# Transformer block with causal attention gated by a quantized feed-forward branch

A Trainium2 kernel in raw Bass, and a series of changes to it. Each change is traced through the code, then its result is given.

The kernel runs four batches: batch 0, a hardware loop over batches 1 and 2, and batch 3, with one instruction stream per engine and explicit semaphores. In each batch SP moves data through scratch DRAM, PE does the projections, scores and value products, ACT does tanh, exp and copies out of PSUM, Pool makes low halves and causal masks, and DVE does layer norm, row maxima and the gates. Projection and score operands are split into a high and a low float32r half and multiplied in three products. Buffers are shared: `stage` overlays `act` and `xn`, and `zbuf` first holds the raw down weights as `raw_d`. Sixteen heads are handled in four groups of ten score slots, and the next batch's norm and query/key projections start during groups 2 and 3 of the current one.

## The inputs

The reference program's inputs, by name, type and shape:

~~~text
L0_attn_x: float32 [4, 512, 256]
L0_attn_Wq: float32 [256, 256]
L0_attn_Wk: float32 [256, 256]
L0_attn_Wv: float32 [256, 256]
L0_attn_Wo: float32 [256, 256]
L0_ffn_wq_gate: int32 [704, 256]
L0_ffn_s_gate: float32 [704]
L0_ffn_wq_up: int32 [704, 256]
L0_ffn_s_up: float32 [704]
L0_ffn_wq_down: int32 [256, 704]
L0_ffn_s_down: float32 [256]
~~~

## The kernel

This version passes the check below.

~~~python
from contextlib import ExitStack
import concourse.bass as bass
from concourse import mybir
ALU = mybir.AluOpType
ACT = mybir.ActivationFunctionType
F32 = mybir.dt.float32
F32R = mybir.dt.float32r
BF16 = mybir.dt.bfloat16
I32 = mybir.dt.int32
P = 128
B, T, D = 4, 512, 256
NH, HD = 16, 16
HID = 704
KD = D // P
TT = T // P
HT = -(-HID // P)
HIDP = HT * P
GH = 4
NG = NH // GH
HH = NH // 2
UNITS = GH * TT
SLOTS = 10
RC = T // HD
Z_TILES = (0, 3)
ROWC = 3 * HD
EPS = 1e-5
ZERO_POINT = 128.0
SCALE = float(HD) ** -0.5
NEG = -1e38
LOWEST = -3e38
MAGIC = float(0x5F3759DF)
NEWTON = 4
LN_STEPS = 2 * TT + 3 + 3 * NEWTON
SM0, SM1, ST0, ST1, BZ, GA, GB, MI = range(8)
MAX_RING = ((SM0, SM1, ST0, ST1), (SM0, SM1, GA))
ST_RING = (GB, ST0, ST1)
QK_BANKS = (GA, SM0, GA, SM1)
QK_SLOTS = (2, 4, 6, 8)
TILE_SLOTS = {m: [divmod(4 * (m - 1) + q, SLOTS) for q in range(4)] for m in range(1, HT)}
def max_bank(g, k):
    ring = MAX_RING[g // 2]
    return ring[(SLOTS * g + k) % 4] if g < 2 else ring[k % 3]
def slot_blocks(k):
    if k < GH:
        return [(k, 0, 0)]
    if k < 2 * GH:
        return [(k - GH, 1, 0), (k - GH, 3, 3 * P)]
    return [(2 * (k - 2 * GH), 2, 0), (2 * (k - 2 * GH) + 1, 2, 2 * P)]
SLOT_OF = {(a, j): (k, c) for k in range(SLOTS) for a, j, c in slot_blocks(k)}
def max_blocks(k):
    return [(a, TT - 1 - j, c) for a, j, c in slot_blocks(k)]
def build(nc, x, wqkvT, woT, wgT, wuT, wdT, sg, su, sd, out):
    with ExitStack() as ctx:
        def sb(name, shape, dt=F32):
            return ctx.enter_context(nc.sbuf_tensor(name, shape, dt))
        def sem(name):
            return ctx.enter_context(nc.semaphore(name))
        ps = ctx.enter_context(nc.psum_tensor("ps", [P, 8, 512], F32))
        qp = sb("qp", [P, NH, T], F32R)
        kp = sb("kp", [P, NH, T], F32R)
        pt = sb("pt", [P, SLOTS, T])
        vt = sb("vt", [P, TT, NH, HD + 1])
        xin = sb("xin", [P, TT, D])
        xh = sb("xh", [P, KD, T], F32R)
        xl = sb("xl", [P, KD, T], F32R)
        wh = sb("wh", [P, KD, 3 * D], F32R)
        wl = sb("wl", [P, KD, 3 * D], F32R)
        woh = sb("woh", [P, KD, D], F32R)
        wol = sb("wol", [P, KD, D], F32R)
        guh = sb("guh", [P, 2, KD, HIDP], F32R)
        gul = sb("gul", [P, 2, KD, HIDP], F32R)
        wdh = sb("wdh", [P, HT, D], F32R)
        wdl = sb("wdl", [P, HT, D], F32R)
        hh = sb("hh", [P, HT, T], F32R)
        hl = sb("hl", [P, HT, T], F32R)
        xn = sb("xn", [P, TT, D])
        zbuf = sb("zbuf", [P, 3, T])
        zs = zbuf[:, 0, :]
        zc = zbuf[:, 1, :]
        lc = zbuf[:, 2, :]
        rl = sb("rl", [P, RC])
        zh = sb("zh", [P, 2, T], F32R)
        zl = sb("zl", [P, 2, T], F32R)
        act = sb("act", [P, 2, T])
        u = sb("u", [P, TT, D])
        fth = sb("fth", [P, D])
        tri = sb("tri", [P, T], BF16)
        ident = sb("ident", [P, P])
        sdb = sb("sdb", [P, D])
        cn = sb("cn", [P, P])
        ctr = sb("ctr", [32, P], F32R)
        mx = sb("mx", [P, UNITS])
        stats = sb("stats", [P, TT, 6])
        mv = sb("mv", [P, TT, 2])
        nw = sb("nw", [P, 4, TT])
        nwi = sb("nwi", [P, 2, TT], I32)
        sgt = sb("sgt", [P, 3, HT])
        hsg = sb("hsg", [P, HT])
        qk_dram = nc.dram_tensor("qk_scratch", [2, 2, HH, 2, HD, T], F32, kind="Internal").ap()
        z_dram = nc.dram_tensor("z_scratch", [NG, P, T], F32, kind="Internal").ap()
        rl_dram = nc.dram_tensor("rl_scratch", [2, HH, T], F32, kind="Internal").ap()
        zero_dram = nc.dram_tensor("zero_scratch", [2, HH, T], F32, kind="Internal").ap()
        x_loaded = sem("x_loaded")
        wqkv_loaded, wo_loaded, gu_loaded, wd_loaded = map(
            sem, ("wqkv_loaded", "wo_loaded", "gu_loaded", "wd_loaded"))
        sc_loaded, sd_loaded, zero_stored = map(sem, ("sc_loaded", "sd_loaded", "zero_stored"))
        qk_stored = [sem(f"qk_stored_{c}") for c in range(4)]
        pack_loaded = [sem("pack_loaded_a"), sem("pack_loaded_b")]
        c_loaded = sem("c_loaded")
        z_stored = sem("z_stored")
        l_loaded = [sem("l_loaded_a"), sem("l_loaded_b")]
        rl_stored = sem("rl_stored")
        z_loaded = [sem("z_loaded_a"), sem("z_loaded_b")]
        res_loaded, out_stored = sem("res_loaded"), sem("out_stored")
        consts, pool_step, gu_float, wd_float = map(sem, ("consts", "pool_step", "gu_float", "wd_float"))
        qp_zero, kp_zero, dve_const = map(sem, ("qp_zero", "kp_zero", "dve_const"))
        kp_ones = [sem("kp_ones_a"), sem("kp_ones_b")]
        hi_done, lo_done, sc_step = map(sem, ("hi_done", "lo_done", "sc_step"))
        ln_step, xn_done, xt_ready, xhi_done, xlo_done = map(
            sem, ("ln_step", "xn_done", "xt_ready", "xhi_done", "xlo_done"))
        qk_ready, qhi_done, qlo_done, v_ready, v_done = map(
            sem, ("qk_ready", "qhi_done", "qlo_done", "v_ready", "v_done"))
        gu_ready, tanh_done, gate_done, h_done, hhi_done, hlo_done = map(
            sem, ("gu_ready", "tanh_done", "gate_done", "h_done", "hhi_done", "hlo_done"))
        f_ready, f_done, fth_done, u_done = map(sem, ("f_ready", "f_done", "fth_done", "u_done"))
        sm_ready, max_done, cn_done, ct_ready, ct_copied = map(
            sem, ("sm_ready", "max_done", "cn_done", "ct_ready", "ct_copied"))
        st_ready, exp_done, mask_done, pv_done, z_copied = map(
            sem, ("st_ready", "exp_done", "mask_done", "pv_done", "z_copied"))
        rl_done, zn_done, zhi_done, o_ready, o_used, out_done = map(
            sem, ("rl_done", "zn_done", "zhi_done", "o_ready", "o_used", "out_done"))
        zlo_done = [sem("zlo_done_a"), sem("zlo_done_b")]
        stage = [act[:], xn[:].rearrange("p i d -> p (i d)").rearrange("p (s n) -> p s n", s=2)] * 2
        flat = pt[:].rearrange("p s n -> p (s n)")
        n_qkv, n_o, n_gu = KD * 3 * D, KD * D, 2 * KD * HIDP
        raw_qkv = flat[:, 0:n_qkv]
        raw_o = flat[:, n_qkv:n_qkv + n_o]
        raw_gu = flat[:, n_qkv + n_o:n_qkv + n_o + n_gu]
        raw_d = zbuf[:].rearrange("p a n -> p (a n)")
        def first(b):
            return isinstance(b, int) and b == 0
        def last(b):
            return isinstance(b, int) and b == B - 1
        def carry(engine, register):
            engine.reg_alu(register, register, 1, ALU.bitwise_or)
        block = ctx.enter_context(nc.Block())
        @block.sync
        def _(sp):
            sp.dma_start(xin[:], x[0].rearrange("(i p) d -> p i d", p=P)).then_inc(x_loaded, 16)
            sp.dma_start(raw_qkv.rearrange("p (k n) -> p k n", k=KD),
                         wqkvT.rearrange("(k p) n -> p k n", p=P)).then_inc(wqkv_loaded, 16)
            g4 = raw_gu.bitcast(I32).rearrange("p (w k n) -> p w k n", w=2, k=KD)
            sp.dma_start(g4[:, 0], wgT.rearrange("(k p) n -> p k n", p=P)).then_inc(gu_loaded, 16)
            sp.dma_start(g4[:, 1], wuT.rearrange("(k p) n -> p k n", p=P)).then_inc(gu_loaded, 16)
            sp.dma_start(raw_o.rearrange("p (k n) -> p k n", k=KD),
                         woT.rearrange("(k p) n -> p k n", p=P)).then_inc(wo_loaded, 16)
            sp.dma_start(sgt[:, 0, :], sg).then_inc(sc_loaded, 16)
            sp.dma_start(sgt[:, 1, :], su).then_inc(sc_loaded, 16)
            sp.dma_start(sdb[:], sd.rearrange("(a d) -> a d", a=1).to_broadcast([P, D])).then_inc(sd_loaded, 16)
            sp.dma_start(raw_d.bitcast(I32).rearrange("p (m n) -> p m n", m=HT),
                         wdT.rearrange("(m p) n -> p m n", p=P)).then_inc(wd_loaded, 16)
            sp.wait_ge(qp_zero, 1)
            sp.dma_start(zero_dram, qp[64:66, 0:HH, :].bitcast(F32)).then_inc(zero_stored, 16)
            sp.wait_ge(dve_const, 1)
            sp.wait_ge(zero_stored, 16)
            def k_ones(half):
                sp.wait_ge(qp_zero, half + 1)
                sp.wait_ge(kp_zero, half + 1)
                sp.dma_start(kp[ROWC:ROWC + 2, HH * half:HH * (half + 1), :].bitcast(F32),
                             u[0:HH, :, :]).then_inc(kp_ones[half], 16)
            def store_z(b, g):
                sp.wait_ge(z_copied, NG * b + g + 1)
                sp.dma_start(z_dram[g], zs).then_inc(z_stored, 16)
            def z_in_scratch(b, g):
                sp.wait_ge(z_stored, 16 * (NG * b + g + 1))
            def load_z(b, g):
                half, part = g // 2, 64 * (g % 2)
                if g == 0 and not first(b):
                    sp.wait_ge(zlo_done[1], b)
                if g == 2:
                    sp.wait_ge(zlo_done[0], b + 1)
                rows = z_dram[g].rearrange("(a r) n -> a r n", a=GH)
                sp.dma_start(zbuf[part:part + 64, 1, :], rows[:, 0:HD, :]).then_inc(z_loaded[half], 16)
            def load_sums(b, half):
                if half == 1:
                    sp.wait_ge(rl_stored, 16 * (2 * b + 1))
                elif not first(b):
                    sp.wait_ge(rl_stored, 32 * b)
                sums = z_dram[2 * half:2 * half + 2].rearrange("g (a r) (d c) -> (g a) r d c", a=GH, c=RC)
                sp.dma_start(rl[:], sums[:, HD, :, :]).then_inc(l_loaded[half], 16)
            def rl_trip(b, half):
                sp.wait_ge(rl_done, 2 * b + half + 1)
                sp.dma_start(rl_dram[half], rl[:]).then_inc(rl_stored, 16)
                sp.wait_ge(rl_stored, 16 * (2 * b + half + 1))
                sp.dma_start(lc, rl_dram[half].rearrange("h (o n) -> h o n", o=1).to_broadcast([HH, HD, T])
                             ).then_inc(z_loaded[half], 16)
            def c_rows(b, g):
                sp.wait_ge(ct_copied, NG * b + g + 1)
                sp.dma_start(qp[ROWC:ROWC + 2, GH * g:GH * (g + 1), :].bitcast(F32),
                             ctr[:].bitcast(F32)).then_inc(c_loaded, 16)
            def store_out(b, p):
                sp.wait_ge(out_done, 2 * b + p + 1)
                sp.dma_start(out[b].rearrange("(i p) d -> p i d", p=P)[:, 2 * p:2 * p + 2, :],
                             xin[:, 2 * p:2 * p + 2, :]).then_inc(out_stored, 16)
            def stack(b, half):
                heads = slice(HH * half, HH * (half + 1))
                if first(b):
                    k_ones(half)
                for w, buf, both, again in ((0, qp, 0, 2 * HD), (1, kp, HD, 0)):
                    sp.wait_ge(qk_stored[2 * half + w], 32 * (b + 1))
                    sp.dma_start(buf[both:both + 2 * HD, heads, :].bitcast(F32),
                                 qk_dram[w, half].rearrange("h s d n -> (s d) h n")).then_inc(pack_loaded[half], 16)
                    sp.dma_start(buf[again:again + HD, heads, :].bitcast(F32),
                                 qk_dram[w, half, :, 0].rearrange("h d n -> d h n")).then_inc(pack_loaded[half], 16)
                    if w == 0:
                        sp.dma_start(qp[ROWC:ROWC + 2, heads, :].bitcast(F32), zero_dram).then_inc(pack_loaded[half], 16)
            def batch(b):
                if not first(b):
                    store_z(b - 1, 3)
                    z_in_scratch(b - 1, 3)
                    load_sums(b - 1, 1)
                stack(b, 1)
                if not first(b):
                    load_z(b - 1, 2)
                    load_z(b - 1, 3)
                    rl_trip(b - 1, 1)
                c_rows(b, 0)
                if first(b):
                    sp.wait_ge(xn_done, TT)
                else:
                    store_out(b - 1, 0)
                    store_out(b - 1, 1)
                    sp.wait_ge(out_stored, 32 * b)
                sp.dma_start(xin[:], x[B - 1 if last(b) else b + 1].rearrange("(i p) d -> p i d", p=P)
                             ).then_inc(x_loaded, 16)
                c_rows(b, 1)
                c_rows(b, 2)
                store_z(b, 0)
                z_in_scratch(b, 0)
                load_z(b, 0)
                c_rows(b, 3)
                store_z(b, 1)
                z_in_scratch(b, 1)
                load_z(b, 1)
                load_sums(b, 0)
                if not last(b):
                    sp.wait_ge(xn_done, TT * (b + 2))
                    sp.dma_start(xin[:], x[b].rearrange("(i p) d -> p i d", p=P)).then_inc(res_loaded, 16)
                rl_trip(b, 0)
                if not last(b):
                    stack(b + 1, 0)
                store_z(b, 2)
            stack(0, 0)
            batch(0)
            with sp.Fori(1, B - 1) as b:
                batch(b)
            batch(B - 1)
            store_z(B - 1, 3)
            z_in_scratch(B - 1, 3)
            load_sums(B - 1, 1)
            load_z(B - 1, 2)
            load_z(B - 1, 3)
            rl_trip(B - 1, 1)
            store_out(B - 1, 0)
            store_out(B - 1, 1)
            sp.wait_ge(out_stored, 32 * B)
        @block.tensor
        def _(pe):
            def split3(dst, lh, ll, rh, rl, start, stop):
                nc.tensor.matmul(dst, lh, rh, start=start, stop=False)
                nc.tensor.matmul(dst, lh, rl, start=False, stop=False)
                return nc.tensor.matmul(dst, ll, rh, start=False, stop=stop)
            def transpose_x(b):
                pe.wait_ge(xn_done, TT * (b + 1))
                if not first(b):
                    pe.wait_ge(max_done, NG * SLOTS * b)
                for k in range(KD):
                    for i in range(TT):
                        last = nc.tensor.transpose(ps[:, SM0 + k, i * P:(i + 1) * P],
                                                   xn[:, i, k * P:(k + 1) * P], ident[:])
                    last.then_inc(xt_ready, 1)
            def project_qk(b, c):
                if c == 0:
                    pe.wait_ge(xlo_done, KD * (b + 1))
                    if first(b):
                        pe.wait_ge(hi_done, 1)
                        pe.wait_ge(lo_done, 1)
                if c == 2:
                    pe.wait_ge(qlo_done, 4 * b + 1)
                col = (c % 2) * D + (c // 2) * P
                for k in range(KD):
                    mm = split3(ps[:, QK_BANKS[c], :], wh[:, k, col:col + P], wl[:, k, col:col + P],
                                xh[:, k, :], xl[:, k, :], k == 0, k == KD - 1)
                mm.then_inc(qk_ready, 1)
            def project_v(b):
                for n in range(2):
                    for i in (2 * n, 2 * n + 1):
                        for k in range(KD):
                            rows = slice(i * P, (i + 1) * P)
                            dst = ps[:, ST0 + n, (i % 2) * D:(i % 2 + 1) * D]
                            last = split3(dst, xh[:, k, rows], xl[:, k, rows], wh[:, k, 2 * D:], wl[:, k, 2 * D:],
                                          k == 0, k == KD - 1)
                    last.then_inc(v_ready, 1)
            def gate_up(b, m, between=None):
                banks = (GA, GB) if m % 2 == 0 else (MI, BZ)
                if m == 0 and first(b):
                    pe.wait_ge(hi_done, 4)
                    pe.wait_ge(lo_done, 4)
                if m == 0:
                    pe.wait_ge(qlo_done, 4 * b + 3)
                if m == 1 and not first(b):
                    pe.wait_ge(f_done, TT * b)
                if m >= 2:
                    pe.wait_ge(h_done, HT * b + m - 1)
                cols = slice(m * P, (m + 1) * P)
                for w in range(2):
                    if w == 1 and m == 0 and not first(b):
                        pe.wait_ge(exp_done, NG * SLOTS * b)
                    if w == 1 and m == 1 and not first(b):
                        pe.wait_ge(z_copied, NG * b)
                    if w == 1 and m == HT - 1:
                        pe.wait_ge(ct_copied, NG * b + 1)
                    for k in range(KD):
                        last = split3(ps[:, banks[w], :], guh[:, w, k, cols], gul[:, w, k, cols],
                                      xh[:, k, :], xl[:, k, :], k == 0, k == KD - 1)
                        if between and (w, k) != (1, 1):
                            between(2 * w + k)
                last.then_inc(gu_ready, 1)
                if between:
                    between(3)
            def maxima_slot(b, g, k):
                if k == 0 and g % 2 == 0:
                    pe.wait_ge(pack_loaded[g // 2], 16 * 5 * (b + 1))
                if k == 0 and first(b) and g % 2 == 0:
                    pe.wait_ge(kp_ones[g // 2], 16)
                n = SLOTS * g + k
                if g == 0 and k == 1:
                    pe.wait_ge(qlo_done, 4 * b + 4)
                if g == 0 and k == 2:
                    pe.wait_ge(v_done, 2 * b + 2)
                if g == 1 and k in (6, 7) and not first(b):
                    pe.wait_ge(o_used, 2 * (b - 1) + k - 5)
                if g == 2 and k == 2:
                    pe.wait_ge(h_done, HT * b + 5)
                depth = len(MAX_RING[g // 2])
                if g < 2 and n >= depth:
                    pe.wait_ge(max_done, NG * SLOTS * b + n - depth + 1)
                if g >= 2 and (g, k) != (2, 2):
                    before = {0: (g - 1, 6 if g == 2 else 9), 1: (g - 1, 7 if g == 2 else 7), 2: (g - 1, 8)}
                    pg, pk = before[k] if k < depth else (g, k - depth)
                    pe.wait_ge(max_done, NG * SLOTS * b + SLOTS * pg + pk + 1)
                for a, i, c in max_blocks(k):
                    h, w = GH * g + a, (i + 1) * P
                    last = nc.tensor.matmul(ps[:, max_bank(g, k), c:c + w], qp[:, h, i * P:(i + 1) * P],
                                            kp[:, h, 0:w], start=True, stop=True)
                last.then_inc(sm_ready, 1)
            def transpose_c(b, g):
                pe.wait_ge(cn_done, 2 * (NG * b + g + 1))
                if g < 2:
                    pe.wait_ge(h_done, HT * b + (4 if g == 0 else HT))
                else:
                    pe.wait_ge(f_done, TT * b + g - 1)
                dst = ps[:, BZ, 0:P] if g == 0 else ps[:, MI, 0:P]
                nc.tensor.transpose(dst, cn[:], ident[:]).then_inc(ct_ready, 1)
            def project_out(b, over_maxima=True):
                for half in range(2):
                    pe.wait_ge(zlo_done[half], b + 1)
                if over_maxima:
                    pe.wait_ge(max_done, NG * SLOTS * (b + 1) + 14)
                for n in range(2):
                    for i in (2 * n, 2 * n + 1):
                        rows = slice(i * P, (i + 1) * P)
                        for k in range(2):
                            dst = ps[:, SM0 + n, (i % 2) * D:(i % 2 + 1) * D]
                            last = split3(dst, zh[:, k, rows], zl[:, k, rows], woh[:, k, :], wol[:, k, :],
                                          k == 0, k == 1)
                    last.then_inc(o_ready, 1)
            def scores_slot(b, g, k):
                if k == 0:
                    pe.wait_ge(c_loaded, 16 * (NG * b + g + 1))
                n = SLOTS * g + k
                if n == 0:
                    pe.wait_ge(h_done, HT * b + 5)
                elif n < 3:
                    pe.wait_ge(max_done, NG * SLOTS * b + 2 * SLOTS - 2 + n)
                else:
                    pe.wait_ge(exp_done, NG * SLOTS * b + n - 2)
                blocks = slot_blocks(k)
                for a, j, c in blocks:
                    h = GH * g + a
                    last = nc.tensor.matmul(ps[:, ST_RING[n % 3], c:c + T - j * P], kp[:, h, j * P:(j + 1) * P],
                                            qp[:, h, j * P:], start=True, stop=True)
                last.then_inc(st_ready, 1)
            def values(b, g, js, stage):
                if js[0] == 0 and g == 0:
                    pe.wait_ge(h_done, HT * (b + 1))
                elif js[0] == 0:
                    pe.wait_ge(z_copied, NG * b + g)
                pe.wait_ge(mask_done, SLOTS * (NG * b + g) + (4, 8, 10)[stage])
                for j in js:
                    for a in range(GH):
                        k, c = SLOT_OF[a, j]
                        last = nc.tensor.matmul(ps[32 * a:32 * a + HD + 1, BZ, j * P:],
                                                vt[:, j, GH * g + a, :], pt[:, k, c:c + T - j * P],
                                                start=(j == 0), stop=(j == 2))
                last.then_inc(pv_done, 1)
            def project_down(b, i, ms):
                if ms[0] == 0 and i == 0:
                    pe.wait_ge(hlo_done, HT * (b + 1))
                    if first(b):
                        pe.wait_ge(hi_done, 5)
                        pe.wait_ge(lo_done, 5)
                elif ms[0] == 0:
                    pe.wait_ge(f_done, TT * b + i)
                if ms[0] == 0 and i + 1 < NG:
                    pe.wait_ge(ct_copied, NG * b + i + 2)
                rows = slice(i * P, (i + 1) * P)
                for m in ms:
                    mm = split3(ps[:, MI, 0:D], hh[:, m, rows], hl[:, m, rows], wdh[:, m, :], wdl[:, m, :],
                                m == 0, m == HT - 1)
                if ms[-1] == HT - 1:
                    mm.then_inc(f_ready, 1)
            def batch(b):
                def last_values(q):
                    if q == 0:
                        values(b - 1, 3, (1, 3), 1)
                    if q == 1:
                        values(b - 1, 3, (2,), 2)
                gate_up(b, 0, None if first(b) else last_values)
                project_v(b)
                for m in range(1, HT):
                    gate_up(b, m, lambda q: maxima_slot(b, *TILE_SLOTS[m][q]))
                    if m == HT - 2:
                        if not first(b):
                            project_out(b - 1)
                        transpose_c(b, 0)
                for g in range(NG):
                    for k in range(SLOTS):
                        scores_slot(b, g, k)
                        if g + 2 < NG:
                            maxima_slot(b, g + 2, k)
                        if g and k == 1:
                            values(b, g - 1, (1, 3), 1)
                        if k == 2 and g + 1 < NG:
                            transpose_c(b, g + 1)
                        if g < 3 and k >= 4:
                            project_down(b, g, (k - 4,))
                        if g == 3 and k < 3:
                            project_down(b, g, (2 * k, 2 * k + 1))
                        if g and k == 4:
                            values(b, g - 1, (2,), 2)
                        if not last(b) and g == 3 and k in QK_SLOTS:
                            project_qk(b + 1, QK_SLOTS.index(k))
                    values(b, g, (0,), 0)
                    if g == 2 and not last(b):
                        transpose_x(b + 1)
            pe.wait_ge(consts, 2)
            transpose_x(0)
            for c in range(4):
                project_qk(0, c)
            batch(0)
            with pe.Fori(1, B - 1) as b:
                batch(b)
            batch(B - 1)
            values(B - 1, 3, (1, 3), 1)
            values(B - 1, 3, (2,), 2)
            project_out(B - 1, over_maxima=False)
        @block.scalar
        def _(act_e):
            act_e.wait_ge(wqkv_loaded, 16)
            nc.scalar.copy(wh[:].rearrange("p k n -> p (k n)"), raw_qkv).then_inc(hi_done, 1)
            def split_gu_hi():
                for w in range(2):
                    act_e.wait_ge(gu_float, w + 1)
                    nc.scalar.copy(guh[:, w].rearrange("p k n -> p (k n)"),
                                   raw_gu[:, w * KD * HIDP:(w + 1) * KD * HIDP]).then_inc(hi_done, 1)
            def split_x(b):
                for k in range(KD):
                    act_e.wait_ge(xt_ready, KD * b + k + 1)
                    if k == 0 and not first(b):
                        act_e.wait_ge(v_ready, 2 * b)
                        act_e.wait_ge(gu_ready, HT * b)
                    nc.scalar.copy(xh[:, k, :], ps[:, SM0 + k, :]).then_inc(xhi_done, 1)
            def chunk_hi(b, c):
                act_e.wait_ge(qk_ready, 4 * b + c + 1)
                if c < 2 and not first(b):
                    act_e.wait_ge(pack_loaded[0], 80 * b)
                    act_e.wait_ge(pack_loaded[1], 80 * b)
                if c == 0 and not first(b):
                    act_e.wait_ge(hlo_done, HT * b)
                if c == 1:
                    act_e.wait_ge(xt_ready, KD * (b + 1))
                if c >= 2:
                    act_e.wait_ge(qk_stored[c - 2], 32 * (b + 1))
                nc.scalar.copy(stage[c][:, 0, :].bitcast(F32R), ps[:, QK_BANKS[c], :]).then_inc(qhi_done, 1)
            def store_qk(b, c):
                act_e.wait_ge(qlo_done, 4 * b + c + 1)
                for s in range(2):
                    act_e.dma_start(qk_dram[c % 2, c // 2, :, s], stage[c][:, s, :]).then_inc(qk_stored[c], 16)
            def hidden_hi(b, m):
                act_e.wait_ge(h_done, HT * b + m + 1)
                if m == 0 and not first(b):
                    act_e.wait_ge(f_ready, TT * b)
                nc.scalar.copy(hh[:, m, :], act[:, m % 2, :]).then_inc(hhi_done, 1)
            def z_hi(b, half):
                act_e.wait_ge(zn_done, 2 * b + half + 1)
                if half == 0 and not first(b):
                    act_e.wait_ge(o_ready, 2 * b)
                nc.scalar.copy(zh[:, half, :], zc).then_inc(zhi_done, 1)
            def copy_c(b, g):
                n = NG * b + g + 1
                act_e.wait_ge(ct_ready, n)
                if g or not first(b):
                    act_e.wait_ge(c_loaded, 16 * (n - 1))
                src = ps[0:32, BZ, 0:P] if g == 0 else ps[0:32, MI, 0:P]
                nc.scalar.copy(ctr[:], src).then_inc(ct_copied, 1)
            def copy_z(b, g):
                act_e.wait_ge(pv_done, 3 * (NG * b + g + 1))
                if g or not first(b):
                    act_e.wait_ge(z_stored, 16 * (NG * b + g))
                nc.scalar.copy(zs, ps[:, BZ, :]).then_inc(z_copied, 1)
            def ffn_tanh(b, i):
                act_e.wait_ge(f_done, TT * b + i + 1)
                if i or not first(b):
                    act_e.wait_ge(u_done, TT * b + i)
                nc.scalar.activation(fth[:], u[:, i, :], ACT.Tanh, scale=0.5).then_inc(fth_done, 1)
            def batch(b):
                if not first(b):
                    ffn_tanh(b - 1, TT - 1)
                    copy_z(b - 1, NG - 1)
                for m in range(HT):
                    if m == 1:
                        for n in range(2):
                            act_e.wait_ge(v_ready, 2 * b + n + 1)
                            nc.scalar.copy(vt[:, 2 * n:2 * n + 2, :, 0:HD],
                                           ps[:, ST0 + n, :].rearrange("p (i h d) -> p i h d", i=2, d=HD)
                                           ).then_inc(v_done, 1)
                    if m == HT - 1:
                        copy_c(b, 0)
                    act_e.wait_ge(gu_ready, HT * b + m + 1)
                    if m >= 2:
                        act_e.wait_ge(hlo_done, HT * b + m - 1)
                    if m == 0:
                        act_e.wait_ge(qk_stored[2], 32 * (b + 1))
                    if m == 0 and first(b):
                        act_e.wait_ge(sc_step, 1)
                    gbank = GA if m % 2 == 0 else MI
                    nc.scalar.activation(act[:, m % 2, :], ps[:, gbank, :], ACT.Tanh,
                                         scale=hsg[:, m:m + 1]).then_inc(tanh_done, 1)
                    if m in Z_TILES and not first(b):
                        z_hi(b - 1, Z_TILES.index(m))
                    hidden_hi(b, m)
                if first(b):
                    act_e.wait_ge(wd_float, 1)
                    nc.scalar.copy(wdh[:].rearrange("p m n -> p (m n)"), raw_d).then_inc(hi_done, 1)
                    act_e.wait_ge(lo_done, 5)
                for g in range(NG):
                    for k in range(SLOTS):
                        act_e.wait_ge(st_ready, SLOTS * (NG * b + g) + k + 1)
                        if k in (0, 4, 8) and not (first(b) and g == 0):
                            act_e.wait_ge(pv_done, 3 * (NG * b + g) - 2 + k // 4)
                        nc.scalar.activation(pt[:, k, :], ps[:, ST_RING[(SLOTS * g + k) % 3], :], ACT.Exp,
                                             scale=SCALE).then_inc(exp_done, 1)
                        if k == 1 and g:
                            ffn_tanh(b, g - 1)
                        if k == 2 and g + 1 < NG:
                            copy_c(b, g + 1)
                        if k == 6 and g:
                            copy_z(b, g - 1)
                        if g == 3 and not last(b):
                            if k == 0:
                                split_x(b + 1)
                            if k in (3, 5, 7, 9):
                                chunk_hi(b + 1, (k - 3) // 2)
                            if k in (5, 7, 9):
                                store_qk(b + 1, (k - 5) // 2)
                if not last(b):
                    store_qk(b + 1, 3)
            split_x(0)
            act_e.wait_ge(wo_loaded, 16)
            nc.scalar.copy(woh[:].rearrange("p k n -> p (k n)"), raw_o).then_inc(hi_done, 1)
            for c in range(4):
                if c == 2:
                    split_gu_hi()
                chunk_hi(0, c)
                if c:
                    store_qk(0, c - 1)
            store_qk(0, 3)
            batch(0)
            with act_e.Fori(1, B - 1) as b:
                batch(b)
            batch(B - 1)
            ffn_tanh(B - 1, TT - 1)
            copy_z(B - 1, NG - 1)
            z_hi(B - 1, 0)
            z_hi(B - 1, 1)
        @block.gpsimd
        def _(pool):
            spare = pool.alloc_register("pool_spare")
            pool.reg_mov(spare, 1)
            nc.gpsimd.memset(ident[:], 0.0).then_inc(pool_step, 1)
            nc.gpsimd.memset(tri[:], 0.0).then_inc(pool_step, 1)
            pool.wait_ge(pool_step, 2)
            nc.gpsimd.affine_select(out=ident[:], in_=ident[:], compare_op=ALU.not_equal, fill=1.0, base=0,
                                    pattern=[[-1, P]], channel_multiplier=1).then_inc(consts, 1)
            nc.gpsimd.affine_select(out=tri[:, T - P:], in_=tri[:, T - P:], compare_op=ALU.is_ge, fill=NEG,
                                    base=0, pattern=[[-1, P]], channel_multiplier=1).then_inc(consts, 1)
            pool.wait_ge(consts, 2)
            for half in range(2):
                heads = slice(HH * half, HH * (half + 1))
                nc.gpsimd.memset(qp[:, heads, :].bitcast(F32), 0.0).then_inc(qp_zero, 1)
                nc.gpsimd.memset(kp[:, heads, :].bitcast(F32), 0.0).then_inc(kp_zero, 1)
                if half == 0:
                    for w in range(2):
                        pool.wait_ge(gu_loaded, 32)
                        part = raw_gu[:, w * KD * HIDP:(w + 1) * KD * HIDP]
                        nc.gpsimd.tensor_scalar(part, part.bitcast(I32), -ZERO_POINT, 1.0,
                                                ALU.add, ALU.mult).then_inc(gu_float, 1)
            pool.wait_ge(qp_zero, 2)
            pool.wait_ge(kp_zero, 2)
            pool.wait_ge(gu_float, 2)
            def split_z(b, half):
                n = 2 * b + half
                pool.wait_ge(zhi_done, n + 1)
                nc.gpsimd.tensor_tensor(zl[:, half, :], zc, zh[:, half, :].bitcast(F32),
                                        ALU.subtract).then_inc(zlo_done[half], 1)
            def batch(b):
                for m in range(HT):
                    if m in Z_TILES and not first(b):
                        split_z(b - 1, Z_TILES.index(m))
                    pool.wait_ge(hhi_done, HT * b + m + 1)
                    nc.gpsimd.tensor_tensor(hl[:, m, :], act[:, m % 2, :], hh[:, m, :].bitcast(F32),
                                            ALU.subtract).then_inc(hlo_done, 1)
                if first(b):
                    pool.wait_ge(wd_loaded, 16)
                    nc.gpsimd.tensor_scalar(raw_d, raw_d.bitcast(I32), -ZERO_POINT, 1.0, ALU.add, ALU.mult).then_inc(wd_float, 1)
                for g in range(NG):
                    for k in range(SLOTS):
                        pool.wait_ge(exp_done, SLOTS * (NG * b + g) + k + 1)
                        blocks = pt[:, k, :].rearrange("p (a c) -> p a c", c=P)
                        step = (4, 3, 2)[k // GH]
                        diag = blocks[:, 0:4:step, :] if k >= GH else blocks[:, 0:1, :]
                        carry(pool, spare)
                        nc.gpsimd.affine_select(out=diag, in_=diag, compare_op=ALU.is_ge, fill=0.0, base=0,
                                                pattern=[[0, diag.shape[1]], [1, P]],
                                                channel_multiplier=-1).then_inc(mask_done, 1)
            batch(0)
            with pool.Fori(1, B - 1) as b:
                batch(b)
            batch(B - 1)
            split_z(B - 1, 0)
            split_z(B - 1, 1)
            pool.wait_ge(consts, spare)
        @block.vector
        def _(dve):
            spare = dve.alloc_register("dve_spare")
            dve.reg_mov(spare, 1)
            nc.vector.memset(u[0:HD, :, :], 1.0).then_inc(dve_const, 1)
            nc.vector.memset(vt[:, :, :, HD:HD + 1], 1.0).then_inc(dve_const, 1)
            nc.vector.memset(cn[:], 0.0).then_inc(dve_const, 1)
            def newton(b):
                s = [LN_STEPS * b]
                def step(ins, wait=True):
                    s[0] = s[0] + 1
                    ins.then_inc(ln_step, 1)
                    if wait:
                        dve.wait_ge(ln_step, s[0])
                dve.wait_ge(x_loaded, 16 * (b + 1))
                if not first(b):
                    dve.wait_ge(qk_stored[3], 32 * b)
                for i in range(TT):
                    step(nc.vector.bn_stats(stats[:, i, :], xin[:, i, :]), i == TT - 1)
                carry(dve, spare)
                for i in range(TT):
                    step(nc.vector.bn_aggr(mv[:, i, :], stats[:, i, :]), i == TT - 1)
                v, y, t = nw[:, 0, :], nw[:, 1, :], nw[:, 2, :]
                step(nc.vector.tensor_scalar(v, mv[:, :, 1], EPS, None, ALU.add))
                step(nc.vector.tensor_scalar(nwi[:, 0, :], v.bitcast(I32), 1, None, ALU.logical_shift_right))
                step(nc.vector.tensor_scalar(y.bitcast(I32), nwi[:, 0, :], -1.0, MAGIC, ALU.mult, ALU.add))
                for _ in range(NEWTON):
                    step(nc.vector.tensor_tensor(t, y, y, ALU.mult))
                    step(nc.vector.scalar_tensor_tensor(t, t, -0.5, v, ALU.mult, ALU.mult))
                    step(nc.vector.scalar_tensor_tensor(y, t, 1.5, y, ALU.add, ALU.mult))
                for i in range(TT):
                    nc.vector.tensor_scalar(xn[:, i, :], xin[:, i, :], mv[:, i, 0:1], nw[:, 1, i:i + 1],
                                            ALU.subtract, ALU.mult).then_inc(xn_done, 1)
            def split_gu_lo():
                for w in range(2):
                    dve.wait_ge(hi_done, 3 + w)
                    nc.vector.tensor_tensor(gul[:, w].rearrange("p k n -> p (k n)"),
                                            raw_gu[:, w * KD * HIDP:(w + 1) * KD * HIDP],
                                            guh[:, w].rearrange("p k n -> p (k n)").bitcast(F32),
                                            ALU.subtract).then_inc(lo_done, 1)
            def invert_sums(b, half):
                if half or not first(b):
                    dve.wait_ge(zn_done, 2 * b + half)
                dve.wait_ge(l_loaded[half], 16 * (b + 1))
                nc.vector.reciprocal(rl[:], rl[:]).then_inc(rl_done, 1)
            def norm_z(b, half):
                dve.wait_ge(z_loaded[half], 48 * (b + 1))
                nc.vector.tensor_tensor(zc, zc, lc, ALU.mult).then_inc(zn_done, 1)
            def hidden(b, m):
                gbank, ubank = (GA, GB) if m % 2 == 0 else (MI, BZ)
                a = act[:, m % 2, :]
                n = HT * b + m + 1
                dve.wait_ge(tanh_done, n)
                nc.vector.scalar_tensor_tensor(a, a, 1.0, ps[:, gbank, :], ALU.add, ALU.mult).then_inc(gate_done, 1)
                dve.wait_ge(gate_done, n)
                nc.vector.scalar_tensor_tensor(a, ps[:, ubank, :], sgt[:, 2, m:m + 1], a,
                                               ALU.mult, ALU.mult).then_inc(h_done, 1)
            def maxima(b, g, k):
                dve.wait_ge(sm_ready, SLOTS * (NG * b + g) + k + 1)
                if k == 0 and (g or not first(b)):
                    dve.wait_ge(cn_done, 2 * (NG * b + g))
                carry(dve, spare)
                for a, i, c in max_blocks(k):
                    w = (i + 1) * P
                    s = ps[:, max_bank(g, k), c:c + w]
                    n = TT * a + i
                    last = nc.vector.tensor_tensor_reduce(s, s, tri[:, T - w:], 1.0, LOWEST, ALU.add, ALU.max,
                                                          mx[:, n:n + 1])
                last.then_inc(max_done, 1)
            def negate(b, g):
                n = NG * b + g + 1
                dve.wait_ge(max_done, SLOTS * n)
                if g or not first(b):
                    dve.wait_ge(ct_ready, n - 1)
                nc.vector.tensor_scalar(cn[:, 0:UNITS].bitcast(F32R), mx[:], -1.0, None, ALU.mult).then_inc(cn_done, 1)
                dve.wait_ge(cn_done, 2 * n - 1)
                nc.vector.scalar_tensor_tensor(cn[:, UNITS:2 * UNITS], mx[:], -1.0, cn[:, 0:UNITS],
                                               ALU.mult, ALU.subtract).then_inc(cn_done, 1)
            def finish(b):
                for n in range(2):
                    k = 2 * b + n + 1
                    dve.wait_ge(o_ready, k)
                    un = u[:, 2 * n:2 * n + 2, :]
                    nc.vector.scalar_tensor_tensor(un, ps[:, SM0 + n, :].rearrange("p (i d) -> p i d", i=2), 0.5, un,
                                                   ALU.mult, ALU.mult).then_inc(o_used, 1)
                    dve.wait_ge(o_used, k)
                    yield_wait(b, n)
                    nc.vector.tensor_tensor(xin[:, 2 * n:2 * n + 2, :], xin[:, 2 * n:2 * n + 2, :], un,
                                            ALU.add).then_inc(out_done, 1)
            def yield_wait(b, n):
                if n == 0:
                    if isinstance(b, int) and b == B - 1:
                        dve.wait_ge(x_loaded, 16 * (B + 1))
                    else:
                        dve.wait_ge(res_loaded, 16 * (b + 1))
            def scale_f(b, i):
                dve.wait_ge(f_ready, TT * b + i + 1)
                if i == 0:
                    if first(b):
                        dve.wait_ge(sd_loaded, 16)
                        dve.wait_ge(kp_ones[0], 16)
                        dve.wait_ge(kp_ones[1], 16)
                    else:
                        dve.wait_ge(out_done, 2 * b)
                nc.vector.tensor_tensor(u[:, i, :], ps[:, MI, 0:D], sdb[:], ALU.mult).then_inc(f_done, 1)
            def gate_f(b, i):
                dve.wait_ge(fth_done, TT * b + i + 1)
                nc.vector.scalar_tensor_tensor(u[:, i, :], fth[:], 1.0, u[:, i, :],
                                               ALU.add, ALU.mult).then_inc(u_done, 1)
            def split_x(b):
                for k in range(KD):
                    dve.wait_ge(xhi_done, KD * b + k + 1)
                    nc.vector.tensor_tensor(xl[:, k, :], ps[:, SM0 + k, :], xh[:, k, :].bitcast(F32),
                                            ALU.subtract).then_inc(xlo_done, 1)
            def chunk_lo(b, c):
                dve.wait_ge(qhi_done, 4 * b + c + 1)
                nc.vector.tensor_tensor(stage[c][:, 1, :].bitcast(F32R), ps[:, QK_BANKS[c], :], stage[c][:, 0, :],
                                        ALU.subtract).then_inc(qlo_done, 1)
            def batch(b):
                if not first(b):
                    scale_f(b - 1, TT - 1)
                    gate_f(b - 1, TT - 1)
                for m in range(HT):
                    for g, k in TILE_SLOTS.get(m, ()):
                        maxima(b, g, k)
                        if k == SLOTS - 1:
                            negate(b, g)
                    if m in Z_TILES and not first(b):
                        norm_z(b - 1, Z_TILES.index(m))
                    hidden(b, m)
                    if m == 1 and not first(b):
                        invert_sums(b - 1, 1)
                    if m == 4 and not first(b):
                        finish(b - 1)
                if first(b):
                    dve.wait_ge(hi_done, 5)
                    nc.vector.tensor_tensor(wdl[:].rearrange("p m n -> p (m n)"), raw_d,
                                            wdh[:].rearrange("p m n -> p (m n)").bitcast(F32),
                                            ALU.subtract).then_inc(lo_done, 1)
                for g in range(NG):
                    for k in range(SLOTS):
                        if g + 2 < NG:
                            maxima(b, g + 2, k)
                        if g and k == 0:
                            scale_f(b, g - 1)
                        if g and k == 3:
                            gate_f(b, g - 1)
                    if g + 2 < NG:
                        negate(b, g + 2)
                    if g == 2 and not last(b):
                        newton(b + 1)
                if not last(b):
                    split_x(b + 1)
                invert_sums(b, 0)
                if not last(b):
                    for c in range(4):
                        chunk_lo(b + 1, c)
            newton(0)
            dve.wait_ge(hi_done, 1)
            nc.vector.tensor_tensor(wl[:].rearrange("p k n -> p (k n)"), raw_qkv,
                                    wh[:].rearrange("p k n -> p (k n)").bitcast(F32),
                                    ALU.subtract).then_inc(lo_done, 1)
            split_x(0)
            dve.wait_ge(hi_done, 2)
            nc.vector.tensor_tensor(wol[:].rearrange("p k n -> p (k n)"), raw_o,
                                    woh[:].rearrange("p k n -> p (k n)").bitcast(F32),
                                    ALU.subtract).then_inc(lo_done, 1)
            for c in range(4):
                if c == 2:
                    split_gu_lo()
                chunk_lo(0, c)
            dve.wait_ge(sc_loaded, 32)
            nc.vector.tensor_scalar(hsg[:], sgt[:, 0, :], 0.5, None, ALU.mult).then_inc(sc_step, 1)
            dve.wait_ge(sc_step, 1)
            nc.vector.tensor_tensor(sgt[:, 2, :], hsg[:], sgt[:, 1, :], ALU.mult).then_inc(sc_step, 1)
            dve.wait_ge(sc_step, 2)
            dve.wait_ge(dve_const, 3)
            batch(0)
            with dve.Fori(1, B - 1) as b:
                batch(b)
            dve.wait_ge(consts, spare)
            batch(B - 1)
            scale_f(B - 1, TT - 1)
            gate_f(B - 1, TT - 1)
            norm_z(B - 1, 0)
            invert_sums(B - 1, 1)
            norm_z(B - 1, 1)
            finish(B - 1)
def kernel(**inputs):
    import numpy as np
    import concourse.bacc as bacc
    from concourse.bass_utils import run_bass_kernel_spmd as run
    a = {k.replace("L0_", ""): np.asarray(v) for k, v in inputs.items()}
    pad = HIDP - HID
    arrays = {
        "x": a["attn_x"],
        "wqkvT": np.ascontiguousarray(np.concatenate([a["attn_Wq"], a["attn_Wk"], a["attn_Wv"]]).T),
        "woT": np.ascontiguousarray(a["attn_Wo"].T),
        "wgT": np.pad(a["ffn_wq_gate"].T, ((0, 0), (0, pad))),
        "wuT": np.pad(a["ffn_wq_up"].T, ((0, 0), (0, pad))),
        "wdT": np.pad(a["ffn_wq_down"].T, ((0, pad), (0, 0))),
        "sg": np.ascontiguousarray(np.pad(a["ffn_s_gate"], (0, pad)).reshape(HT, P).T),
        "su": np.ascontiguousarray(np.pad(a["ffn_s_up"], (0, pad)).reshape(HT, P).T),
        "sd": a["ffn_s_down"],
    }
    nc = bacc.Bacc("TRN2", target_bir_lowering=False, num_devices=1)
    aps = [nc.dram_tensor(f"in_{n}", v.shape, mybir.dt.from_np(v.dtype), kind="ExternalInput").ap()
           for n, v in arrays.items()]
    out = nc.dram_tensor("out_0", (B, T, D), F32, kind="ExternalOutput").ap()
    build(nc, *aps, out)
    r = run(nc, [{f"in_{n}": v for n, v in arrays.items()}], core_ids=[0])
    return r.results[0]["out_0"]
~~~

## The check

Each version is built for the chip and then run in the instruction-level simulator with its race detector on. The run must end, and the outputs must be finite and agree with the reference within bounds. A version can fail by a data race (a PSUM bank conflict among them), a semaphore race, a deadlock, NaN or inf, wrong values, a read of memory that it has not written, or a refusal by the build. The simulator fills memory that was never written with NaN and refuses most reads of bytes that still belong to an earlier tile.

## Change 1, to the kernel above

~~~diff
--- before.py
+++ after.py
@@ -619,6 +619,8 @@
             pool.wait_ge(qp_zero, 2)
             pool.wait_ge(kp_zero, 2)
             pool.wait_ge(gu_float, 2)
+            pool.wait_ge(wd_loaded, 16)
+            nc.gpsimd.tensor_scalar(raw_d, raw_d.bitcast(I32), -ZERO_POINT, 1.0, ALU.add, ALU.mult).then_inc(wd_float, 1)
             def split_z(b, half):
                 n = 2 * b + half
                 pool.wait_ge(zhi_done, n + 1)
@@ -631,9 +633,6 @@
                     pool.wait_ge(hhi_done, HT * b + m + 1)
                     nc.gpsimd.tensor_tensor(hl[:, m, :], act[:, m % 2, :], hh[:, m, :].bitcast(F32),
                                             ALU.subtract).then_inc(hlo_done, 1)
-                if first(b):
-                    pool.wait_ge(wd_loaded, 16)
-                    nc.gpsimd.tensor_scalar(raw_d, raw_d.bitcast(I32), -ZERO_POINT, 1.0, ALU.add, ALU.mult).then_inc(wd_float, 1)
                 for g in range(NG):
                     for k in range(SLOTS):
                         pool.wait_ge(exp_done, SLOTS * (NG * b + g) + k + 1)
@@ -667,7 +666,7 @@
                         dve.wait_ge(ln_step, s[0])
                 dve.wait_ge(x_loaded, 16 * (b + 1))
                 if not first(b):
-                    dve.wait_ge(qk_stored[3], 32 * b)
+                    dve.wait_ge(qk_stored[1], 32 * b)
                 for i in range(TT):
                     step(nc.vector.bn_stats(stats[:, i, :], xin[:, i, :]), i == TT - 1)
                 carry(dve, spare)
~~~

The change moves Pool's conversion of `raw_d` from the first batch to the setup code, and makes `newton` wait on `qk_stored[1]` instead of `qk_stored[3]`. Two things are to be checked: whether the chunk 3 stores that read `xn` have landed before `newton` rewrites it, and whether `zbuf` holds the converted `raw_d` untouched until `wdh` and `wdl` are made.

`store_qk(b, 3)` reads `xn` with two DMAs, adding 32 to `qk_stored[3]` per batch. In `stack(b, 1)` SP waits for `qk_stored[3]` at 32 * (b + 1) before it issues the two loads into `kp`. That call issues five DMAs of 16, so PE's wait for `pack_loaded[1]` at 80 * (b + 1) in `maxima_slot(b, 2, 0)` takes in both. DVE waits for that slot's `sm_ready` in `maxima(b, 2, 0)`, during its g = 0, and reaches `newton(b + 1)` only at the end of g = 2. The chunk 3 stores of batch b have therefore landed before `xn` is rewritten.

`raw_d` is all of `zbuf`: 6 * 256 = 3 * 512 elements. SP issues its load ahead of SP's first wait, so Pool's setup wait is met. ACT makes `wdh` after `wd_float`, and DVE makes `wdl` after `hi_done` 5, adding the fifth `lo_done`. The first later writer, `copy_z(0, 0)`, stands behind ACT's `act_e.wait_ge(lo_done, 5)`. `load_z(0, 0)` needs `z_copied` 1, and `rl_trip(0, 0)` comes behind it on SP. Nothing touches the converted weights in between.

Verdict: it passes the check.

Result: the version passed the check.

## Change 2, to the kernel above

~~~diff
--- before.py
+++ after.py
@@ -171,7 +171,6 @@
             def store_z(b, g):
                 sp.wait_ge(z_copied, NG * b + g + 1)
                 sp.dma_start(z_dram[g], zs).then_inc(z_stored, 16)
-            def z_in_scratch(b, g):
                 sp.wait_ge(z_stored, 16 * (NG * b + g + 1))
             def load_z(b, g):
                 half, part = g // 2, 64 * (g % 2)
@@ -206,6 +205,8 @@
                 heads = slice(HH * half, HH * (half + 1))
                 if first(b):
                     k_ones(half)
+                if not first(b):
+                    sp.wait_ge(st_ready, NG * SLOTS * b - (0 if half else 2 * SLOTS))
                 for w, buf, both, again in ((0, qp, 0, 2 * HD), (1, kp, HD, 0)):
                     sp.wait_ge(qk_stored[2 * half + w], 32 * (b + 1))
                     sp.dma_start(buf[both:both + 2 * HD, heads, :].bitcast(F32),
@@ -217,7 +218,6 @@
             def batch(b):
                 if not first(b):
                     store_z(b - 1, 3)
-                    z_in_scratch(b - 1, 3)
                     load_sums(b - 1, 1)
                 stack(b, 1)
                 if not first(b):
@@ -236,11 +236,9 @@
                 c_rows(b, 1)
                 c_rows(b, 2)
                 store_z(b, 0)
-                z_in_scratch(b, 0)
                 load_z(b, 0)
                 c_rows(b, 3)
                 store_z(b, 1)
-                z_in_scratch(b, 1)
                 load_z(b, 1)
                 load_sums(b, 0)
                 if not last(b):
@@ -256,7 +254,6 @@
                 batch(b)
             batch(B - 1)
             store_z(B - 1, 3)
-            z_in_scratch(B - 1, 3)
             load_sums(B - 1, 1)
             load_z(B - 1, 2)
             load_z(B - 1, 3)
~~~

The change folds the wait of `z_in_scratch` into `store_z`, and makes `stack` wait on `st_ready` after the first batch. Two things are to be checked: whether the `st_ready` counts in `stack` are reached without work that SP has yet to issue, and whether every read of `z_dram` by `load_z` and `load_sums` follows a wait for its store.

`stack(b + 1, 0)` waits for `st_ready` at 40b + 20. SP reaches it only after `store_z(b, 1)`, which waits for `z_copied` 4b + 2. ACT runs `copy_z(b, 1)` at g = 2, k = 6, behind an exp that waited for `st_ready` 40b + 27, so the count is already there. `stack(b, 1)` waits for 40b. SP has just passed `store_z(b - 1, 3)`, whose `z_copied` 4b comes from a copy behind batch b - 1's last exp, which waited for `st_ready` 40b. Neither wait needs anything that SP still has to issue.

`store_z(b, g)` now issues its store and then waits for `z_stored` at 16 * (4b + g + 1), a count its own DMA completes. `load_z(b, 0)` and `load_z(b, 1)` each follow the `store_z` of their group. `load_sums(b, 0)` follows both. Group 2 is stored and awaited at the end of SP's batch and group 3 at the start of the next one, or after the last batch, so `load_sums` for half 1 and `load_z` for groups 2 and 3 also come behind both waits.

Verdict: it passes the check.

Result: the version passed the check.

## Change 3, to the kernel above

~~~diff
--- before.py
+++ after.py
@@ -130,7 +130,8 @@
         rl_done, zn_done, zhi_done, o_ready, o_used, out_done = map(
             sem, ("rl_done", "zn_done", "zhi_done", "o_ready", "o_used", "out_done"))
         zlo_done = [sem("zlo_done_a"), sem("zlo_done_b")]
-        stage = [act[:], xn[:].rearrange("p i d -> p (i d)").rearrange("p (s n) -> p s n", s=2)] * 2
+        stage = [act[:], xn[:].rearrange("p i d -> p (i d)").rearrange("p (s n) -> p s n", s=2),
+                 hl[:, HT - 2:, :].bitcast(F32), hh[:, HT - 2:, :].bitcast(F32)]
         flat = pt[:].rearrange("p s n -> p (s n)")
         n_qkv, n_o, n_gu = KD * 3 * D, KD * D, 2 * KD * HIDP
         raw_qkv = flat[:, 0:n_qkv]
@@ -170,6 +171,7 @@
                              u[0:HH, :, :]).then_inc(kp_ones[half], 16)
             def store_z(b, g):
                 sp.wait_ge(z_copied, NG * b + g + 1)
+                load_sums(b, g)
                 sp.dma_start(z_dram[g], zs).then_inc(z_stored, 16)
             def z_in_scratch(b, g):
                 sp.wait_ge(z_stored, 16 * (NG * b + g + 1))
@@ -181,13 +183,13 @@
                     sp.wait_ge(zlo_done[0], b + 1)
                 rows = z_dram[g].rearrange("(a r) n -> a r n", a=GH)
                 sp.dma_start(zbuf[part:part + 64, 1, :], rows[:, 0:HD, :]).then_inc(z_loaded[half], 16)
-            def load_sums(b, half):
-                if half == 1:
+            def load_sums(b, g):
+                half, part = g // 2, 64 * (g % 2)
+                if g == 2:
                     sp.wait_ge(rl_stored, 16 * (2 * b + 1))
-                elif not first(b):
+                elif g == 0 and not first(b):
                     sp.wait_ge(rl_stored, 32 * b)
-                sums = z_dram[2 * half:2 * half + 2].rearrange("g (a r) (d c) -> (g a) r d c", a=GH, c=RC)
-                sp.dma_start(rl[:], sums[:, HD, :, :]).then_inc(l_loaded[half], 16)
+                sp.dma_start(rl[part:part + 64, :], zbuf[HD::32, 0, :]).then_inc(l_loaded[half], 16)
             def rl_trip(b, half):
                 sp.wait_ge(rl_done, 2 * b + half + 1)
                 sp.dma_start(rl_dram[half], rl[:]).then_inc(rl_stored, 16)
~~~

The change moves `stage[2]` and `stage[3]` into `hl` and `hh`, and has `store_z` call a per-group `load_sums` that reads `zs` directly. Two things are to be checked: whether every `load_sums` call reads the intended sums, with `copy_z` and `invert_sums` waiting for it, and whether `store_qk`'s reads of `hl` and `hh` finish before the next hidden tiles are written.

`store_z(b, g)` calls `load_sums(b, g)` behind its `z_copied` wait, and `zbuf[HD::32, 0, :]` is partitions 16, 48, 80 and 112, group g's four sum rows. But `load_sums(b, 0)` also remains after `load_z(b, 1)` and refills `rl[0:64]` while `zs` holds group 1. `invert_sums(0, 0)` still waits for 16, which the first of these loads fills, and `copy_z` waits for `z_stored` but not for `l_loaded`. These are faults, yet none acts before `copy_z(0, 0)` at g = 1, k = 6, after ACT's loop over hidden tiles.

That loop breaks first. `stage[3]` is tiles 4 and 5 of `hh`, which `store_qk(0, 3)` reads at the end of setup. `hidden_hi(0, 4)` writes `hh[:, 4, :]` after `h_done` 5. The wait at m = 0 is for `qk_stored[2]`; it covers `hl`, since Pool follows through `hhi_done`. SP's wait for `qk_stored[3]` in `stack(0, 1)` reaches PE no earlier than the `c_loaded` wait of `scores_slot(0, 0, 0)`, after all six tiles; tile 4's maxima belong to group 1. So ACT overwrites `hh` tile 4 while chunk 3's store may be reading it, a data race.

Verdict: it fails with a data race.

Result: the version failed with a data race.

~~~text
RaceCondition: Single-core race (core 0)
WRITE(hh) without proper synchronization with prior op READ(hh) that updates qk_stored_3 to 16, but this WRITE only waited on qk_stored_3 >= 0. The prior op is SDMA packets on HWDGE queue of Activation (qActDynamicHW) engines 0,1,2,3,4,5,6,7 (#6 on engine 0).
Prior Instruction I-2219 : ACT DMACopy wait:S[qlo_done]>=4 out=[dt.float32@qk_scratch_set+393216:[[16384, 8], [512, 16], [1, 512]]] in=[dt.float32@hh_set+2048:[[3072, 128], [1, 1], [1, 512]]] queue=qActDynamicHW mode=Copy oob_is_err=True cce_op=AluOpType.bypass single_packet=False ant_dge_precooked=False  update:S[qk_stored_3]+=16
Current Instruction I-2249 : ACT TensorCopy wait:S[h_done]>=5 out=[dt.float32r@hh_set+2048:[[3072, 128], [1, 512]]] in=[dt.float32@act_set:[[1024, 128], [1, 512]]]  update:S[hhi_done]++1
~~~
